# A change to a kernel

A Trainium2 kernel in raw Bass. Each change is traced through the code before it is run; then its result is given, and at the end why.

## The inputs

From the reference program:

~~~python
kernel_name = 'mk_conv_preact_d1_conv_nchw128_r4_0f927a'
~~~

The reference program's inputs, by name, type and shape:

~~~text
x: float32 [2, 32, 64, 64]
L0_conv_e0b0c1: float32 [32, 32, 3, 3]
L0_conv_e0b0c2: float32 [32, 32, 3, 3]
L0_conv_e0b1c1: float32 [32, 32, 3, 3]
L0_conv_e0b1c2: float32 [32, 32, 3, 3]
L0_conv_e1b0c1: float32 [32, 32, 3, 3]
L0_conv_e1b0c2: float32 [32, 32, 3, 3]
L0_conv_e1b0ds: float32 [32, 32, 1, 1]
L0_conv_e1b1c1: float32 [32, 32, 3, 3]
L0_conv_e1b1c2: float32 [32, 32, 3, 3]
L0_conv_e2b0c1: float32 [32, 32, 3, 3]
L0_conv_e2b0c2: float32 [32, 32, 3, 3]
L0_conv_e2b0ds: float32 [32, 32, 1, 1]
L0_conv_e2b1c1: float32 [32, 32, 3, 3]
L0_conv_e2b1c2: float32 [32, 32, 3, 3]
L0_conv_dec0w: float32 [32, 32, 2, 2]
L0_conv_dec1w: float32 [32, 32, 2, 2]
~~~

## The kernel

This version passes the check below. Parts that the changes do not touch are left out, as marked.

~~~python
from contextlib import ExitStack
from concourse import mybir
F32 = mybir.dt.float32
F32R = mybir.dt.float32r
BF16 = mybir.dt.bfloat16
ACT = mybir.ActivationFunctionType
ALU = mybir.AluOpType
IMAGES, CH, SIDE = 2, 32, 64
P = 4 * CH
BLOCKS = [SIDE // 2, SIDE // 4, SIDE // 8]
FRONT = [2, 2, 1]
EVEN_ROWS = [f + b + 1 for f, b in zip(FRONT, BLOCKS)]
EVEN_COLS = [38, 22, 12]
ODD_ROWS = [b + 1 for b in BLOCKS]
ODD_COLS = [BLOCKS[0] + 1, BLOCKS[1] + 1, BLOCKS[2] + 2]
FLAT_PITCH = BLOCKS[0] + 1
FLAT = (BLOCKS[0] + 2) * FLAT_PITCH + 2
ODD0_PITCH = 36
PITCH_1 = BLOCKS[1] + 1
FLAT_1 = (BLOCKS[1] + 2) * PITCH_1 + 2
RUN_1 = ODD_ROWS[1] * PITCH_1 + 1
EARLY_RUN = 8 * PITCH_1
ODD1_PITCH = BLOCKS[1] + 2
BN_SCALE = float(1.0 / (1.0 + 0.001) ** 0.5)
GN_EPS = 1e-5
BANK = 512
BANKS = 8
STATS = 6
STATS_ROWS = [(0, 10), (10, 12), (22, 10)]
VALUES = STATS * len(STATS_ROWS)
NORM_ROWS = [(0, 12), (12, 20)]
LOW_ROWS = [(12, 11), (23, 9)]
WARM_UP = [22, 14]
FILL = 2
DEC0_BANKS = [4, 5, 6, 7]
BY_ACT = {3, 7}
RAW_SLOTS = 4
RELU_SLOTS = 4
WEIGHTS = [
    ("e0b0c1", 4, 1.0), ("e0b0c2", 4, BN_SCALE ** 2), ("e0b1c1", 4, BN_SCALE), ("e0b1c2", 4, BN_SCALE),
    ("e1b0c1", 7, BN_SCALE), ("e1b0c2", 4, BN_SCALE), ("e1b0ds", 1, BN_SCALE),
    ("e1b1c1", 4, BN_SCALE), ("e1b1c2", 4, BN_SCALE),
    ("e2b0c1", 7, BN_SCALE), ("e2b0c2", 4, BN_SCALE), ("e2b0ds", 1, BN_SCALE),
    ("e2b1c1", 4, BN_SCALE), ("e2b1c2", 4, BN_SCALE),
    ("dec0w", 4, BN_SCALE), ("dec1w", 4, BN_SCALE ** 3),
]
STAGE_NAMES = [w[0] for w in WEIGHTS if not w[0].endswith("ds")]
STAGE = {name: s for s, name in enumerate(STAGE_NAMES)}
W_INDEX = {name: k for k, (name, _, _) in enumerate(WEIGHTS)}
WHOLE = [(1, 1), (1, 2), (2, 1), (2, 2), (0, 0)]
SIDES = [(0, 0, 2 * CH, 2 * CH, (0, 1)), (0, 2 * CH, 2 * CH, 2 * CH, (0, 2)),
         (1, 0, CH, CH, (1, 0)), (1, CH, 3 * CH, CH, (1, 0)),
         (1, 2 * CH, CH, CH, (2, 0)), (1, 3 * CH, 3 * CH, CH, (2, 0))]
SIDES_BY_ACT = {(1, 0): 2, (1, 1): 2, (2, 0): 3, (2, 1): 2}
class Stage:
    def __init__(self, name, kind, level, rows, residual=None, shortcut=None):
        self.name, self.kind, self.level, self.rows = name, kind, level, rows
        self.residual, self.shortcut = residual, shortcut
        self.together = level == 2 or kind in ("dec0", "dec1")
        self.direct = level > 0
        self.from_bank = self.direct and kind == "even"
        if kind in ("dec0", "dec1"):
            self.total = 2 if kind == "dec0" else 8
            return
        self.total = ODD_ROWS[level] if kind in ("odd", "down") else BLOCKS[level]
STAGES = [
    Stage("e0b0c1", "odd", 0, 11),
    Stage("e0b0c2", "even", 0, 16, residual="normed"),
    Stage("e0b1c1", "odd", 0, 11),
    Stage("e0b1c2", "even", 0, 16, residual="block0"),
    Stage("e1b0c1", "down", 1, 17),
    Stage("e1b0c2", "even", 1, 16, shortcut="e1b0ds"),
    Stage("e1b1c1", "odd", 1, 17),
    Stage("e1b1c2", "even", 1, 16, shortcut="identity"),
    Stage("e2b0c1", "down", 2, 9),
    Stage("e2b0c2", "even", 2, 8, shortcut="e2b0ds"),
    Stage("e2b1c1", "odd", 2, 9),
    Stage("e2b1c2", "even", 2, 8, shortcut="identity"),
    Stage("dec0w", "dec0", 1, 1),
    Stage("dec1w", "dec1", 0, 1),
]
RELU_WIDTH = STAGES[0].rows * ODD_COLS[0] + 1
class Piece:
    def __init__(self, stage, index, images, row, rows):
        self.stage, self.index, self.images, self.row, self.rows = stage, index, images, row, rows
def cut_pieces():
    pieces = []
    for s, stage in enumerate(STAGES):
        for images in [range(IMAGES)] if stage.together else [range(i, i + 1) for i in range(IMAGES)]:
            for row in range(0, stage.total, stage.rows):
                pieces.append(Piece(s, len(pieces), images, row, min(stage.rows, stage.total - row)))
    return pieces
PIECES = cut_pieces()
def last_piece(stage, images, last_row):
    return max(p.index for p in PIECES if p.stage == stage and p.images[0] <= images[-1]
               and images[0] <= p.images[-1] and p.row <= last_row)
def last_row_read(piece):
    stage = STAGES[piece.stage]
    end = piece.row + piece.rows - 1
    if stage.kind == "odd":
        return min(end, BLOCKS[stage.level] - 1)
    if stage.kind == "down":
        return min(2 * end, BLOCKS[stage.level - 1] - 1)
    if stage.kind == "even":
        return end + 1
    return BLOCKS[2] - 1 if stage.kind == "dec0" else piece.row // 4
def build(nc, x, consts, weights, out):
    ctx = ExitStack()
    with ctx:
        def sb(name, shape, dt=F32):
            return ctx.enter_context(nc.sbuf_tensor(name, shape, dt))
        def sem(name):
            return ctx.enter_context(nc.semaphore(name))
        x_sb = sb("x_sb", [P, IMAGES, 32, 32])
        normed = sb("normed", [P, IMAGES, 32, 32])
        block0 = sb("block0", [P, IMAGES, 32, 32])
        skip0 = sb("skip0", [P, 8, IMAGES, 2, 8, 8])
        skip1 = sb("skip1", [P, 2, 2, 2, IMAGES, 8, 8], F32R)
        result = sb("result", [P, 8, IMAGES * 2 * 64])
        split0 = sb("split0", [P, 2, IMAGES, 2, 2, FLAT_1], F32R)
        even = [None] + [sb(f"even{v}", [P, 2, IMAGES, EVEN_ROWS[v], EVEN_COLS[v]], F32R) for v in (1, 2)]
        odd0 = sb("odd0", [P, 2, IMAGES, ODD_ROWS[0], ODD0_PITCH], F32R)
        flat1 = odd0[:].rearrange("p h i r c -> p (h i r c)")[:, 0:2 * IMAGES * FLAT_1].rearrange(
            "p (h i n) -> p h i n", h=2, i=IMAGES)
        odd2 = sb("odd2", [P, 2, IMAGES, ODD_ROWS[2], ODD_COLS[2]], F32R)
        corner2 = sb("corner2", [P, 2, IMAGES, BLOCKS[2], BLOCKS[2]], F32R)
        odd1_size, corner1_size = 2 * IMAGES * ODD_ROWS[1] * ODD1_PITCH, 2 * IMAGES * BLOCKS[1] ** 2
        shared = sb("shared", [P, 3 * odd1_size + corner1_size], F32R)
        flat0 = shared[:, 0:2 * IMAGES * FLAT].rearrange("p (h i n) -> p h i n", h=2, i=IMAGES)
        sides_1 = shared[:, 0:4 * IMAGES * RUN_1].rearrange("p (s h i n) -> p s h i n", s=2, h=2, i=IMAGES)
        odd1 = shared[:, 2 * odd1_size:3 * odd1_size].rearrange("p (h i r c) -> p h i r c", h=2, i=IMAGES,
                                                                r=ODD_ROWS[1])
        corner1 = shared[:, 3 * odd1_size:3 * odd1_size + corner1_size].rearrange(
            "p (h i r c) -> p h i r c", h=2, i=IMAGES, r=BLOCKS[1])
        odd = [odd0[:, :, :, :, 0:ODD_COLS[0]], odd1[:, :, :, :, 0:ODD_COLS[1]], odd2[:]]
        corner = [corner1, corner2[:]]
        sides_flat = shared[:, 0:8 * ODD_ROWS[2] * ODD_COLS[2]]
        sides = [None, sides_1, sides_flat.rearrange("p (s h i r c) -> p s h i r c", s=2, h=2, i=IMAGES,
                                                     r=ODD_ROWS[2])]
        up = shared[:, 3 * odd1_size:3 * odd1_size + corner1_size].rearrange("p (h q n) -> p h q n", h=2, q=2)
        inside = [sb(f"inside{v}", [P, IMAGES if v == 2 else 1, ODD_ROWS[v], ODD_COLS[v]]) for v in range(3)]
        zeros = sb("zeros", [P, BANK // 2], BF16)
        relu = sb("relu", [P, RELU_SLOTS, RELU_WIDTH])
        raw = sb("raw", [P, RAW_SLOTS, max(m for _, m, _ in WEIGHTS), P])
        w_sb = [sb(f"w_{n}", [P, 2, m, P], F32R) for n, m, _ in WEIGHTS]
        same_channel = sb("same_channel", [P, P])
        quad_mask = sb("quad_mask", [P, 4])[:]
        eye_r = sb("eye_r", [P, P], F32R)
        stats = sb("stats", [P, IMAGES, VALUES])
        moments = sb("moments", [P, IMAGES, 2])
        eps4 = sb("eps4", [P, 2])
        scratch = sb("scratch", [P, IMAGES, 8])
        psum = ctx.enter_context(nc.psum_tensor("psum", [P, BANKS, BANK], F32))
        const_loaded = sem("const_loaded")
        eye_loaded = sem("eye_loaded")
        x_loaded = [[sem(f"x_loaded{i}_{h}") for h in range(len(STATS_ROWS))] for i in range(IMAGES)]
        w_loaded = [sem(f"w_loaded_{n}") for n, _, _ in WEIGHTS]
        zeros_set = sem("zeros_set")
        eye_ready = sem("eye_ready")
        ground_set = sem("ground_set")
        norm_step = sem("norm_step")
        stats_spread = sem("stats_spread")
        stats_summed = sem("stats_summed")
        moments_ready = sem("moments_ready")
        deviation = sem("deviation")
        scale_ready = sem("scale_ready")
        norm_ready = sem("norm_ready")
        norm_hi_first = sem("norm_hi_first")
        norm_hi = sem("norm_hi")
        norm_lo_first = sem("norm_lo_first")
        norm_lo = sem("norm_lo")
        w_hi = sem("w_hi")
        w_lo_first = sem("w_lo_first")
        w_lo = sem("w_lo")
        summed = sem("summed")
        relu_ready = sem("relu_ready")
        hi_ready = sem("hi_ready")
        lo_ready = sem("lo_ready")
        lo_kept = sem("lo_kept")
        hi_direct = sem("hi_direct")
        lo_direct = sem("lo_direct")
        dec0_summed = sem("dec0_summed")
        up_hi = sem("up_hi")
        up_lo = sem("up_lo")
        last_summed = sem("last_summed")
        corner_by_dve = sem("corner_by_dve")
        sides_by_act = sem("sides_by_act")
        sides_by_dve = sem("sides_by_dve")
        corner_ready = sem("corner_ready")
        skip1_ready = sem("skip1_ready")
        skip0_scaled = sem("skip0_scaled")
        skip0_added = sem("skip0_added")
        skip0_ready = sem("skip0_ready")
        result_relu = sem("result_relu")
        result_added = sem("result_added")
        result_ready = sem("result_ready")
        stored = sem("stored")
        def wait_w_lo(engine, k):
            if k == 0:
                engine.wait_ge(w_lo_first, 1)
            else:
                engine.wait_ge(w_lo, k)
        def even_inside(level, half, images, row, rows):
            f, b = FRONT[level], BLOCKS[level]
            at = even[level][:, half, images[0]:images[-1] + 1, f + row:f + row + rows, f:f + b]
            return at if len(images) > 1 else at[:, 0]
        def flat_inside(half, images, row, rows):
            start = (row + 1) * FLAT_PITCH + 1
            lines = flat0[:, half, images[0], start:start + rows * FLAT_PITCH]
            return lines.rearrange("p (r c) -> p r c", c=FLAT_PITCH)[:, :, 0:BLOCKS[0]]
        def plane_inside(half, image, i, j, row=0, rows=BLOCKS[1], start=0, count=P):
            first = (row + 1) * PITCH_1 + 1
            lines = split0[start:start + count, half, image, i, j, first:first + rows * PITCH_1]
            return lines.rearrange("p (r c) -> p r c", c=PITCH_1)[:, :, 0:BLOCKS[1]]
        def planes_inside(half, image, i, row, rows):
            first = (row + 1) * PITCH_1 + 1
            lines = split0[:, half, image, i, :, first:first + rows * PITCH_1]
            return lines.rearrange("p j (r c) -> p j r c", c=PITCH_1)[:, :, :, 0:BLOCKS[1]]
        def flat1_inside(half, image):
            lines = flat1[:, half, image, PITCH_1 + 1:PITCH_1 + 1 + BLOCKS[1] * PITCH_1]
            return lines.rearrange("p (r c) -> p r c", c=PITCH_1)[:, :, 0:BLOCKS[1]]
        def made_by(piece, half):
            stage = STAGES[piece.stage]
            if stage.direct:
                return lo_direct if half else hi_direct
            if half == 0:
                return hi_ready
            return lo_ready if stage.residual is None else lo_kept
        def wait_half(engine, index, half):
            signal = made_by(PIECES[index], half)
            engine.wait_ge(signal, sum(made_by(p, half) is signal for p in PIECES[:index + 1]))
        def wait_relu(engine, index):
            if STAGES[PIECES[index].stage].from_bank:
                wait_half(engine, index, 1)
            else:
                engine.wait_ge(relu_ready, sum(not STAGES[p.stage].from_bank for p in PIECES[:index + 1]))
        def bank_of(piece):
            return psum[:, piece.index % BANKS, :]
        def blocks_in(flat, piece):
            stage = STAGES[piece.stage]
            cols = ODD_COLS[stage.level] if stage.kind in ("odd", "down") else BLOCKS[stage.level]
            count = len(piece.images)
            if count == 1:
                return flat[:, 0:piece.rows * cols].rearrange("p (r c) -> p r c", c=cols)
            return flat[:, 0:count * piece.rows * cols].rearrange("p (i r c) -> p i r c", i=count, c=cols)
        def fp32_of(piece):
            if STAGES[piece.stage].residual is not None:
                return block0[:, piece.images[0], piece.row:piece.row + piece.rows, :]
            return blocks_in(relu[:, piece.index % RELU_SLOTS, :], piece)
        def split_of(piece, half):
            stage = STAGES[piece.stage]
            if stage.kind in ("odd", "down"):
                at = odd[stage.level][:, half, piece.images[0]:piece.images[-1] + 1,
                                      piece.row:piece.row + piece.rows, :]
                return at if len(piece.images) > 1 else at[:, 0]
            if stage.name == "e0b0c2":
                return flat_inside(half, piece.images, piece.row, piece.rows)
            if stage.name == "e1b0c2":
                return flat1_inside(half, piece.images[0])
            return even_inside(stage.level, half, piece.images, piece.row, piece.rows)
        def dec0_sums(row):
            return psum[:, DEC0_BANKS[2 * row]:DEC0_BANKS[2 * row] + 2, 0:128]
        def up_half(half, row):
            return up[:, half, row].rearrange("p (j n) -> p j n", j=2)
        def last_bank(n):
            return psum[:, n, 0:256]
        def skip0_of(n):
            return skip0[:, n].rearrange("p i j a b -> p (i j a b)")
        def side_copy(level, image, copy, run=(0, RUN_1)):
            side, to, start, count, (sy, sx) = copy
            f = FRONT[level - 1] - 2
            if level == 1:
                first = sy // 2 * PITCH_1 + sx // 2
                source = split0[start:start + count, :, image, sy % 2, sx % 2, first + run[0]:first + run[1]]
                return sides[level][to:to + count, side, :, image, run[0]:run[1]], source.bitcast(F32)
            else:
                source = even[level - 1][start:start + count, :, image, f + sy:f + sy + 2 * ODD_ROWS[level] - 1:2,
                                         f + sx:f + sx + 2 * ODD_COLS[level] - 1:2]
            return sides[level][to:to + count, side, :, image], source.bitcast(F32)
        def corner_copy(level, image, q):
            f, b, i, j = FRONT[level - 1], BLOCKS[level - 1], q // 2, q % 2
            if level == 1:
                first = PITCH_1 + 1
                source = split0[0:CH, :, image, i, j, first:first + BLOCKS[1] * PITCH_1].rearrange(
                    "p h (r c) -> p h r c", c=PITCH_1)[:, :, :, 0:BLOCKS[1]]
            else:
                source = even[level - 1][0:CH, :, image, f + i:f + b:2, f + j:f + b:2]
            return corner[level - 1][CH * q:CH * q + CH, :, image], source.bitcast(F32)
        def source_of_level(level, image):
            return last_piece(STAGE["e0b1c2" if level == 1 else "e1b1c2"], [image], BLOCKS[level - 1] - 1)
        LEVEL0 = [p for p in PIECES if STAGES[p.stage].level == 0 and STAGES[p.stage].kind != "dec1"]
        LAST = [p for p in PIECES if STAGES[p.stage].kind == "dec1"]
        DEC0 = [p for p in PIECES if STAGES[p.stage].kind == "dec0"]
        spare = result[:].rearrange("p n c -> p (n c)")
        eye = spare[:, 4 * P:5 * P]
        spread = spare[:, 5 * P:5 * P + IMAGES * 4 * VALUES].rearrange("p (i q s) -> p i q s", i=IMAGES, q=4)
        block = ctx.enter_context(nc.Block())
        @block.sync
        def _(sp):
            def load_x(image):
                for n, (row, rows) in enumerate(STATS_ROWS):
                    sp.dma_start(x_sb[:, image, row:row + rows, :],
                                 x[:, image, row:row + rows, :]).then_inc(x_loaded[image][n], 16)
            load_x(0)
            sp.dma_start(same_channel[:], consts[:, 0:P]).then_inc(const_loaded, 16)
            for k, (name, products, _) in enumerate(WEIGHTS):
                if k >= RAW_SLOTS:
                    wait_w_lo(sp, k - RAW_SLOTS)
                sp.dma_start(raw[:, k % RAW_SLOTS, 0:products, :], weights[k][:]).then_inc(w_loaded[k], 16)
                if k == 0:
                    load_x(1)
                if k == 1:
                    sp.dma_start(eye, consts[:, P + 4:]).then_inc(eye_loaded, 16)
            stores = [(0, 1), (1, 1), (2, 2), (4, 2), (6, 2)]
            for first, count in stores:
                done = range(first + count)
                sp.wait_ge(result_ready, len([n for n in done if n not in BY_ACT]))
                if any(n in BY_ACT for n in done):
                    sp.wait_ge(result_added, len([n for n in done if n in BY_ACT]))
                sp.dma_start(out[:, first:first + count], result[:, first:first + count]).then_inc(stored, 16)
            sp.wait_ge(stored, 16 * len(stores))
        @block.gpsimd
        def _(pool):
            first = FLAT_PITCH + 1
            every = flat0.bitcast(F32).rearrange("p h i n -> p (h i) n")
            pool.memset(every[:, :, 0:first], 0.0)
            pool.memset(every[:, :, BLOCKS[0] * FLAT_PITCH + first - 1:], 0.0)
            pool.memset(every[:, :, first - 1 + FLAT_PITCH:BLOCKS[0] * FLAT_PITCH + 1:FLAT_PITCH],
                        0.0).then_inc(zeros_set, 1)
            def ground_1(lines):
                pool.memset(lines[:, :, 0:PITCH_1 + 1], 0.0)
                pool.memset(lines[:, :, (BLOCKS[1] + 1) * PITCH_1:], 0.0)
                pool.memset(lines[:, :, 2 * PITCH_1:(BLOCKS[1] + 1) * PITCH_1:PITCH_1], 0.0).then_inc(zeros_set, 1)
            ground_1(split0[:].bitcast(F32).rearrange("p h i a b n -> p (h i a b) n"))
            for v in (1, 2):
                f, b = FRONT[v], BLOCKS[v]
                maps = even[v][:].bitcast(F32).rearrange("p h i r c -> p (h i) r c")
                pool.memset(maps[:, :, 0:f, :], 0.0)
                pool.memset(maps[:, :, f + b:, :], 0.0)
                pool.memset(maps[:, :, f:f + b, 0:f], 0.0)
                pool.memset(maps[:, :, f:f + b, f + b:], 0.0).then_inc(zeros_set, 1)
            for image in range(IMAGES):
                pool.wait_ge(norm_ready, 2 * image + 2)
                pool.wait_ge(norm_hi, image + 1)
                for row, rows in LOW_ROWS:
                    pool.tensor_tensor(flat_inside(1, [image], row, rows), normed[:, image, row:row + rows, :],
                                       flat_inside(0, [image], row, rows).bitcast(F32),
                                       ALU.subtract).then_inc(norm_lo, 1)
            for piece in LEVEL0:
                if STAGES[piece.stage].residual is None:
                    wait_half(pool, piece.index, 0)
                    pool.tensor_tensor(split_of(piece, 1), fp32_of(piece), split_of(piece, 0).bitcast(F32),
                                       ALU.subtract).then_inc(lo_ready, 1)
            pool.wait_ge(summed, last_piece(STAGE["e0b1c2"], range(IMAGES), BLOCKS[0] - 1) + 1)
            ground_1(flat1.bitcast(F32).rearrange("p h i n -> p (h i) n"))
            wait_half(pool, last_piece(STAGE["e1b0c1"], range(IMAGES), 0), 1)
            for image in range(IMAGES):
                pool.wait_ge(skip0_scaled, image + 1)
                pool.tensor_tensor(normed[:, image], normed[:, image], x_sb[:, image], ALU.add).then_inc(skip0_added, 1)
            wait_half(pool, source_of_level(2, IMAGES - 1), 1)
            pool.wait_ge(corner_by_dve, 1)
            for i in range(2):
                for j in range(2):
                    first = FRONT[1]
                    source = even[1][:, :, :, first + i:first + BLOCKS[1]:2, first + j:first + BLOCKS[1]:2]
                    last = pool.tensor_copy(skip1[:, :, i, j], source.bitcast(F32))
                last.then_inc(skip1_ready, 1)
            for count, n in enumerate(sorted(BY_ACT)):
                pool.wait_ge(skip0_ready, IMAGES)
                pool.wait_ge(result_relu, count + 1)
                pool.tensor_tensor(result[:, n], result[:, n], skip0_of(n), ALU.add).then_inc(result_added, 1)
        @block.scalar
        def _(act):
            def weights_hi(k):
                _, products, scale = WEIGHTS[k]
                act.wait_ge(w_loaded[k], 16)
                act.activation(w_sb[k][:, 0], raw[:, k % RAW_SLOTS, 0:products, :], ACT.Copy,
                               scale=scale).then_inc(w_hi, 1)
            def gather_corners(level, image, quadrants=range(4)):
                for q in quadrants:
                    last = act.activation(*corner_copy(level, image, q), ACT.Copy)
                if quadrants[-1] == 3:
                    last.then_inc(corner_ready, 1)
            def gather_sides(level, image):
                wait_half(act, source_of_level(level, image), 1)
                for copy in SIDES[:SIDES_BY_ACT[level, image]]:
                    target, source = side_copy(level, image, copy)
                    last = act.activation(target, source, ACT.Copy)
                last.then_inc(sides_by_act, 1)
            act.wait_ge(ground_set, 1)
            act.activation(scratch[:, 0, 7:8], eps4[:, 0:1], ACT.Sqrt)
            for image in range(IMAGES):
                act.wait_ge(moments_ready, image + 1)
                act.activation(scratch[:, image, 0:1], moments[:, image, 1:2], ACT.Sqrt,
                               bias=eps4[:, 0:1], scale=4.0).then_inc(deviation, 1)
                if image == 0:
                    weights_hi(0)
                    act.wait_ge(zeros_set, 1)
                act.wait_ge(scale_ready, image + 1)
                row, rows = NORM_ROWS[1]
                act.activation(flat_inside(0, [image], row, rows), x_sb[:, image, row:row + rows, :],
                               ACT.Identity, bias=scratch[:, image, 6:7],
                               scale=scratch[:, image, 5:6]).then_inc(norm_hi, 1)
            act.wait_ge(eye_loaded, 16)
            act.activation(eye_r[:], eye, ACT.Copy).then_inc(eye_ready, 1)
            for piece in LEVEL0:
                wait_relu(act, piece.index)
                if STAGES[piece.stage].name == "e0b1c2":
                    for i in range(2):
                        last = act.activation(planes_inside(0, piece.images[0], i, piece.row // 2, piece.rows // 2),
                                              fp32_of(piece)[:, i::2].rearrange("p r (c b) -> p b r c", b=2), ACT.Relu)
                    last.then_inc(hi_ready, 1)
                else:
                    act.activation(split_of(piece, 0), fp32_of(piece), ACT.Relu).then_inc(hi_ready, 1)
                if piece.index + 1 < len(WEIGHTS):
                    weights_hi(piece.index + 1)
                if piece is LEVEL0[-3]:
                    gather_sides(1, 0)
                if piece is LEVEL0[-2]:
                    gather_corners(1, 0)
            def scale_skip0(image):
                act.activation(normed[:, image], block0[:, image], ACT.Relu, scale=BN_SCALE).then_inc(skip0_scaled, 1)
            wait_half(act, LEVEL0[-2].index, 1)
            for copy in SIDES[:SIDES_BY_ACT[1, 1]] + SIDES[-1:]:
                act.activation(*side_copy(1, 1, copy, (0, EARLY_RUN)), ACT.Copy)
            wait_half(act, LEVEL0[-1].index, 1)
            for copy in SIDES[:SIDES_BY_ACT[1, 1]]:
                last = act.activation(*side_copy(1, 1, copy, (EARLY_RUN, RUN_1)), ACT.Copy)
            last.then_inc(sides_by_act, 1)
            scale_skip0(0)
            gather_corners(1, 1)
            scale_skip0(1)
            gather_sides(2, 0)
            gather_corners(2, 0)
            gather_sides(2, 1)
            gather_corners(2, 1, range(3, 4))
            for image in range(IMAGES):
                act.wait_ge(skip0_added, image + 1)
                for q in range(4):
                    for i in range(2):
                        row = 2 * i + q // 2
                        source = normed[:, image, row::4, q % 2::2].rearrange("p a (b j) -> p a j b", j=2)
                        target = skip0[:, 4 * i + q, image].rearrange("p j a b -> p a j b")
                        last = act.activation(target, source, ACT.Copy)
                last.then_inc(skip0_ready, 1)
            for row in range(2):
                act.wait_ge(dec0_summed, row + 1)
                act.activation(up_half(0, row), dec0_sums(row), ACT.Relu).then_inc(up_hi, 1)
            for n in sorted(BY_ACT):
                act.wait_ge(last_summed, n // 4 + 1)
                act.activation(result[:, n], last_bank(n), ACT.Relu).then_inc(result_relu, 1)
        @block.vector
        def _(dve):
            steps = [0]
            def step(instruction):
                steps[0] += 1
                instruction.then_inc(norm_step, 1)
                dve.wait_ge(norm_step, steps[0])
            def weights_lo(k):
                _, products, scale = WEIGHTS[k]
                dve.wait_ge(w_hi, k + 1)
                dve.scalar_tensor_tensor(out=w_sb[k][:, 1], in0=raw[:, k % RAW_SLOTS, 0:products, :], scalar=scale,
                                         in1=w_sb[k][:, 0].bitcast(F32), op0=ALU.mult,
                                         op1=ALU.subtract).then_inc(w_lo, 1)
            def add_stats(image):
                for n, (row, rows) in enumerate(STATS_ROWS):
                    dve.wait_ge(x_loaded[image][n], 16)
                    last = dve.bn_stats(stats[:, image, STATS * n:STATS * (n + 1)], x_sb[:, image, row:row + rows, :])
                step(last)
                dve.tensor_tensor(spread[:, image], stats[:, image].unsqueeze(1).to_broadcast([P, 4, VALUES]),
                                  quad_mask.unsqueeze(2).to_broadcast([P, 4, VALUES]),
                                  ALU.mult).then_inc(stats_spread, 1)
            def norm_rows(image, part):
                row, rows = NORM_ROWS[part]
                dve.tensor_scalar(normed[:, image, row:row + rows, :], x_sb[:, image, row:row + rows, :],
                                  moments[:, image, 0:1], scratch[:, image, 5:6], ALU.subtract,
                                  ALU.mult).then_inc(norm_ready, 1)
            def norm(image):
                dve.wait_ge(stats_summed, image + 1)
                dve.bn_aggr(moments[:, image], psum[:, BANKS - 1, 0:4 * VALUES]).then_inc(moments_ready, 1)
                mean, s = moments[:, image, 0:1], scratch[:, image]
                dve.wait_ge(moments_ready, image + 1)
                step(dve.tensor_scalar(s[:, 1:2], moments[:, image, 1:2], 4.0, 4.0 * GN_EPS, ALU.mult, ALU.add))
                dve.reciprocal(s[:, 3:4], s[:, 1:2]).then_inc(norm_step, 1)
                steps[0] += 1
                dve.wait_ge(deviation, image + 1)
                step(dve.reciprocal(s[:, 2:3], s[:, 0:1]))
                step(dve.scalar_tensor_tensor(out=s[:, 5:6], in0=s[:, 3:4], scalar=s[:, 0:1], in1=s[:, 2:3],
                                              op0=ALU.mult, op1=ALU.add))
                if image == 0:
                    dve.wait_ge(zeros_set, 1)
                row, rows = NORM_ROWS[0]
                dve.tensor_scalar(flat_inside(0, [image], row, rows), x_sb[:, image, row:row + rows, :], mean,
                                  s[:, 5:6], ALU.subtract, ALU.mult).then_inc(norm_hi_first, 1)
                dve.tensor_scalar(s[:, 6:7], s[:, 5:6], mean, -1.0, ALU.mult, ALU.mult).then_inc(scale_ready, 1)
                if image == 0:
                    dve.wait_ge(w_hi, 1)
                    dve.tensor_tensor(w_sb[0][:, 1], raw[:, 0, 0:4, :], w_sb[0][:, 0].bitcast(F32),
                                      ALU.subtract).then_inc(w_lo_first, 1)
            def norm_lo_rows(image):
                row, rows = NORM_ROWS[0]
                norm_rows(image, 0)
                dve.wait_ge(norm_ready, image * len(NORM_ROWS) + 1)
                dve.wait_ge(norm_hi_first, image + 1)
                dve.tensor_tensor(flat_inside(1, [image], row, rows), normed[:, image, row:row + rows, :],
                                  flat_inside(0, [image], row, rows).bitcast(F32),
                                  ALU.subtract).then_inc(norm_lo_first, 1)
                norm_rows(image, 1)
            dve.memset(zeros[:], 0.0)
            dve.memset(quad_mask, 0.0)
            dve.memset(eps4[:], 4.0 * GN_EPS).then_inc(ground_set, 1)
            def masks(levels):
                for v in levels:
                    last = dve.memset(inside[v][:], 1.0)
                step(last)
                for v in levels:
                    b = BLOCKS[v]
                    for m in range(IMAGES if v == 2 else 1):
                        mask = inside[v][:, m]
                        dve.memset(mask[0:64, 0, 0:b + 1], 0.0)
                        dve.memset(mask[64:128, b, 0:b + 1], 0.0)
                        if ODD_COLS[v] > b + 1:
                            dve.memset(mask[:, :, b + 1:], 0.0)
                        for i in range(2):
                            dve.memset(mask[64 * i:64 * i + 32, 1 - i:b + 1 - i, 0:1], 0.0)
                            last = dve.memset(mask[64 * i + 32:64 * i + 64, 1 - i:b + 1 - i, b:b + 1], 0.0)
                step(last)
            def side_copies(level, image, first, count):
                for copy in SIDES[first:first + count]:
                    last = dve.tensor_copy(*side_copy(level, image, copy))
                if first + count == len(SIDES):
                    last.then_inc(sides_by_dve, 1)
            def side_starts():
                wait_half(dve, LEVEL0[-2].index, 1)
                first = SIDES_BY_ACT[1, 1]
                for copy in SIDES[first:-1]:
                    dve.tensor_copy(*side_copy(1, 1, copy, (0, EARLY_RUN)))
            def side_rests():
                first = SIDES_BY_ACT[1, 1]
                for copy in SIDES[first:]:
                    last = dve.tensor_copy(*side_copy(1, 1, copy, (EARLY_RUN, RUN_1)))
                last.then_inc(sides_by_dve, 1)
            masks([0])
            for q in range(4):
                last = dve.memset(quad_mask[CH * q:CH * q + CH, q:q + 1], 1.0)
            step(last)
            add_stats(0)
            norm(0)
            add_stats(1)
            norm_lo_rows(0)
            norm(1)
            norm_lo_rows(1)
            for piece in PIECES[:DEC0[0].index]:
                stage = STAGES[piece.stage]
                image, rows = piece.images[0], slice(piece.row, piece.row + piece.rows)
                dve.wait_ge(summed, piece.index + 1)
                sums = blocks_in(bank_of(piece), piece)
                if stage.residual is None and not stage.from_bank and piece.index >= RELU_SLOTS:
                    before = PIECES[piece.index - RELU_SLOTS]
                    wait_half(dve, before.index, 1)
                if stage.kind in ("odd", "down"):
                    mask = inside[stage.level][:] if len(piece.images) > 1 else inside[stage.level][:, 0, rows, :]
                for target, signal in ([(split_of(piece, 0), hi_direct)] if stage.direct else []) + \
                        ([] if stage.from_bank else [(fp32_of(piece), relu_ready)]):
                    if stage.kind in ("odd", "down"):
                        last = dve.scalar_tensor_tensor(out=target, in0=sums, scalar=0.0, in1=mask,
                                                        op0=ALU.max, op1=ALU.mult)
                    elif stage.residual == "normed":
                        dve.wait_ge(norm_ready, 2 * image + 2)
                        last = dve.tensor_tensor(target, normed[:, image, rows, :], sums, ALU.add)
# ... lines 571 to 613 left out
                elif piece is LEVEL0[-1]:
                    wait_half(dve, piece.index, 1)
                    side_rests()
                elif piece.index in (source_of_level(level, image) for level in (1, 2)) and piece is not LEVEL0[-3]:
                    wait_half(dve, piece.index, 1)
                    first = SIDES_BY_ACT[stage.level + 1, image]
                    side_copies(stage.level + 1, image, first, len(SIDES) - first)
                    if stage.level == 1 and image == 1:
                        for q in range(3):
                            last = dve.tensor_copy(*corner_copy(2, 1, q))
# ... lines 624 to 630 left out
            for n in range(8):
                if n in BY_ACT:
                    continue
                dve.wait_ge(last_summed, n // 4 + 1)
                dve.scalar_tensor_tensor(out=result[:, n], in0=last_bank(n), scalar=0.0, in1=skip0_of(n),
                                         op0=ALU.max, op1=ALU.add).then_inc(result_ready, 1)
        @block.tensor
        def _(pe):
            def products(target, terms, first=True, final=True, skip=False):
                for n, (w, moving) in enumerate(terms):
                    last = pe.matmul(target, w, moving, start=(first and n == 0),
                                     stop=(final and n == len(terms) - 1), skip_group_check=skip)
                return last
            def wait_source(piece, half):
                last = last_row_read(piece)
                if piece.stage == 0:
                    second = last >= NORM_ROWS[1][0]
                    pe.wait_ge(norm_lo_first if half else norm_hi_first, piece.images[0] + 1)
                    if second and half:
                        pe.wait_ge(norm_lo, 2 * piece.images[0] + (1 if last < sum(LOW_ROWS[0]) else 2))
                    elif second:
                        pe.wait_ge(norm_hi, piece.images[0] + 1)
                else:
                    wait_half(pe, last_piece(piece.stage - 1, piece.images, last), half)
            def sum_stats(image):
                pe.wait_ge(stats_spread, image + 1)
                pe.wait_ge(const_loaded, 16)
                pe.matmul(psum[:, BANKS - 1, 0:4 * VALUES], same_channel[:, 0:P],
                          spread[:, image].rearrange("p q s -> p (q s)"),
                          start=True, stop=True).then_inc(stats_summed, 1)
            def warm_up(count, bank=BANKS - 2):
                for _ in range(count):
                    pe.matmul(psum[:, bank, 0:256], zeros[:, 0:P], zeros[:, 0:256], start=True, stop=True)
            def dec1_round(row, part, moving, first=False, final=False):
                w = w_sb[W_INDEX["dec1w"]]
                for q in range(4):
                    lines = slice(CH * q, CH * q + CH)
                    last = pe.matmul(last_bank(4 * row + q), w[lines, part, q],
                                     moving[lines, row].rearrange("p (j i n) -> p i j n", j=2, i=IMAGES),
                                     start=first, stop=final, skip_group_check=True)
                return last
            skip_flat = skip1[:].rearrange("p h r j i a b -> p h r (j i a b)")
            skip_rounds = [(0, 0), (1, 0), (0, 1)]
            def skip_round(row, n):
                part, half = skip_rounds[n]
                dec1_round(row, part, skip_flat[:, half], first=(n == 0))
# ... lines 677 to 681 left out
            for piece in PIECES[:DEC0[0].index]:
# ... lines 683 to 694 left out
                flat_columns = piece.rows * FLAT_PITCH + piece.rows * FLAT_PITCH % 2
                if stage.kind == "odd" and level == 0:
                    target = bank_of(piece)[:, 0:flat_columns]
                elif stage.kind in ("odd", "down") and level == 1:
                    target = bank_of(piece)[:, 0:RUN_1]
                terms = []
                if stage.shortcut == "identity":
                    if piece.row == 0 and level == 1:
                        pe.wait_ge(eye_ready, 1)
                    terms = [(eye_r[:], flat1_inside(half, images[0]) if level == 1 else
                              even_inside(level, half, images, piece.row, piece.rows)) for half in range(2)]
                elif stage.shortcut is not None:
# ... lines 707 to 717 left out
                    if level == 2:
                        pe.wait_ge(*corners)
                shortcut_last = stage.shortcut is not None and stage.shortcut != "identity" and level == 1
                started = len(terms) > 0 and not shortcut_last
                if started:
                    products(target, terms, final=False)
# ... lines 724 to 729 left out
                def moving(half, s):
# ... lines 731 to 734 left out
                    if stage.name == "e1b1c1":
                        first = s // shifts * PITCH_1 + s % shifts
                        return flat1[:, half, images[0], first:first + RUN_1]
                    if stage.kind == "odd" and level == 0:
                        start = (piece.row + s // shifts) * FLAT_PITCH + s % shifts
                        return flat0[:, half, images[0], start:start + flat_columns]
# ... lines 741 to 757 left out
                if stage.kind == "down":
                    whole = [[moving(half, shifts * sy + sx) for sy, sx in WHOLE] for half in range(2)]
                    if level == 2:
                        for image in images:
                            wait_half(pe, source_of_level(2, image), 0)
                            for n, m in enumerate(whole[0]):
                                pe.matmul(target[:, image], w[:, 0, n], m[:, image], start=(image == 0 and n == 0),
                                          stop=False, skip_group_check=True)
                        wait_w_lo(pe, k)
# ... lines 767 to 785 left out
                    products(target, terms, first=False, skip=level == 2).then_inc(summed, 1)
                    continue
                wait_source(piece, 0)
                products(target, [(w[:, 0, s], moving(0, s)) for s in range(shifts ** 2)],
# ... lines 790 to 793 left out
                if piece.index == 0:
                    target_0, low_terms_0 = target, low_terms
                    continue
                if piece.index == 1:
                    sum_stats(1)
                    target_1, low_terms_1 = target, low_terms
                    continue
                if piece.index == 2:
                    wait_source(PIECES[0], 1)
# ... lines 803 to 813 left out
            def dec0_round(quadrants, part, moving, first=False, final=False):
                for q in quadrants:
                    lines = slice(CH * q, CH * q + CH)
                    last = pe.matmul(psum[:, DEC0_BANKS[q], 0:128], w[lines, part, q], moving[lines],
                                     start=first, stop=final, skip_group_check=True)
                return last
# ... lines 820 to 845 left out
def blocks_of(image_map):
    n, c, h, w = image_map.shape
    return image_map.reshape(n, c, h // 2, 2, w // 2, 2).transpose(3, 5, 1, 0, 2, 4).reshape(4 * c, n, h // 2, w // 2)
def conv_blocks(w, stride):
    import numpy as np
    shifts = stride + 1
    packed = np.zeros((2, 2, w.shape[1], shifts, shifts, 2, 2, w.shape[0]), w.dtype)
    for i, s, o in np.ndindex(2, shifts, 2):
        dy = 2 * s + i - stride * o - (stride - 1)
        for j, t, p in np.ndindex(2, shifts, 2):
            dx = 2 * t + j - stride * p - (stride - 1)
            if 0 <= dy < 3 and 0 <= dx < 3:
                packed[i, j, :, s, t, o, p, :] = w[:, :, dy, dx].T
    return packed.reshape(4 * w.shape[1], shifts * shifts, 4 * w.shape[0])
def pack_sides(packed):
    import numpy as np
    whole = [packed[:, 3 * sy + sx] for sy, sx in WHOLE]
    pairs = np.zeros((P, 2, P), packed.dtype)
    for side, to, start, count, (sy, sx) in SIDES:
        pairs[to:to + count, side] = packed[start:start + count, 3 * sy + sx]
    return np.concatenate([np.stack(whole, 1), pairs], 1)
def shortcut_blocks(w):
    import numpy as np
    packed = np.zeros((4, w.shape[1], 1, 4, w.shape[0]), w.dtype)
    for q in range(4):
        packed[q, :, 0, q, :] = w[:, :, 0, 0].T
    return packed.reshape(4 * w.shape[1], 1, 4 * w.shape[0])
def deconv_blocks(w):
    import numpy as np
    packed = np.zeros((4, w.shape[0], 4, 4 * w.shape[1]), w.dtype)
    for q in range(4):
        packed[q, :, q, :] = w.transpose(0, 2, 3, 1).reshape(w.shape[0], -1)
    return packed.reshape(4 * w.shape[0], 4, 4 * w.shape[1])
def kernel(**inputs):
# ... lines 880 to 901 left out
    ap = {n: nc.dram_tensor(n, a.shape, F32, kind="ExternalInput").ap() for n, a in arrays.items()}
    out = nc.dram_tensor("out", (P, 8, IMAGES * 2 * 64), F32, kind="ExternalOutput").ap()
# ... lines 904 to 908 left out
~~~

## The check

Each version is built for the chip and then run in the instruction-level simulator with its race detector on. The run must end, and the outputs must be finite and agree with the reference within bounds. A version can fail by a data race, a semaphore race, a deadlock, NaN or inf, wrong values, a read of memory that it has not written, or a refusal by the build. The simulator fills memory that was never written with NaN and refuses most reads of bytes that still belong to an earlier tile. The race detector takes semaphore waits and drains, with what follows from them, as order. Queue order serves between TensorE's matmuls and transposes, except in the row-tile case below; on another engine it does not order a compute instruction's write after an earlier compute instruction's read, whatever the distance. It also counts as data races, when nothing orders them, two engines on one PSUM bank and 32-partition quadrant, reads included; two matmuls from different row tiles of one tiling mode into one bank and quadrant; and two Pool instructions in which different Q7 cores both read or both write the same 16 partitions, the cores being counted from each operand's start partition. A wait on an engine's compute instruction covers its earlier compute instructions. Most reads of SBUF or PSUM bytes last written under another tensor's name are refused, padding included.

## Change 1, to the kernel above

~~~diff
--- before.py
+++ after.py
@@ -26,7 +26,8 @@
 BANK = 512
 BANKS = 8
 STATS = 6
-STATS_ROWS = [(0, 10), (10, 12), (22, 10)]
+STATS_ROWS = [(0, 6), (6, 13), (19, 13)]
+BY_ACT_QUEUE = 1
 VALUES = STATS * len(STATS_ROWS)
 NORM_ROWS = [(0, 12), (12, 20)]
 LOW_ROWS = [(12, 11), (23, 9)]
@@ -146,6 +147,7 @@
         same_channel = sb("same_channel", [P, P])
         quad_mask = sb("quad_mask", [P, 4])[:]
         eye_r = sb("eye_r", [P, P], F32R)
+        touched = sb("touched", [P, 2])
         stats = sb("stats", [P, IMAGES, VALUES])
         moments = sb("moments", [P, IMAGES, 2])
         eps4 = sb("eps4", [P, 2])
@@ -155,6 +157,7 @@
         eye_loaded = sem("eye_loaded")
         x_loaded = [[sem(f"x_loaded{i}_{h}") for h in range(len(STATS_ROWS))] for i in range(IMAGES)]
         w_loaded = [sem(f"w_loaded_{n}") for n, _, _ in WEIGHTS]
+        w_touched = sem("w_touched")
         zeros_set = sem("zeros_set")
         eye_ready = sem("eye_ready")
         ground_set = sem("ground_set")
@@ -299,6 +302,8 @@
         def _(sp):
             def load_x(image):
                 for n, (row, rows) in enumerate(STATS_ROWS):
+                    if image == 0 and n == BY_ACT_QUEUE:
+                        continue
                     sp.dma_start(x_sb[:, image, row:row + rows, :],
                                  x[:, image, row:row + rows, :]).then_inc(x_loaded[image][n], 16)
             load_x(0)
@@ -387,6 +392,10 @@
                     target, source = side_copy(level, image, copy)
                     last = act.activation(target, source, ACT.Copy)
                 last.then_inc(sides_by_act, 1)
+            row, rows = STATS_ROWS[BY_ACT_QUEUE]
+            act.dma_start(x_sb[:, 0, row:row + rows, :],
+                          x[:, 0, row:row + rows, :]).then_inc(x_loaded[0][BY_ACT_QUEUE], 16)
+            act.dma_start(touched[:], weights[0][:, 0, 0:2]).then_inc(w_touched, 16)
             act.wait_ge(ground_set, 1)
             act.activation(scratch[:, 0, 7:8], eps4[:, 0:1], ACT.Sqrt)
             for image in range(IMAGES):
~~~

### Trace

1. Hunks in order.
   - Hunk 1: `STATS_ROWS` becomes `[(0, 6), (6, 13), (19, 13)]`, and `BY_ACT_QUEUE = 1` is new.
   - Hunk 2: SBUF tensor `touched`, [P, 2] fp32.
   - Hunk 3: semaphore `w_touched`.
   - Hunk 4: `load_x(0)` on SP skips chunk 1.
   - Hunk 5: ACT issues two DMAs before its first wait. One loads `x_sb` rows 6 to 18 of image 0 and adds 16 to `x_loaded[0][1]`. The other loads `weights[0][:, 0, 0:2]` into `touched` and adds 16 to `w_touched`.

2. Do the chunks tile the image? 0..5, 6..18 and 19..31 give 6 + 13 + 13 = 32 rows, with no gap and no overlap. `len(STATS_ROWS)` is still 3, so `VALUES` is 18. `stats` is [P, 2, 18], `spread` takes 2*4*18 = 144 columns from 640 in `spare`, and the stats matmul writes 72 columns. All of these shapes stand.

3. Is the statistic still right with unequal chunks? `bn_stats` gets 192, 416 and 416 elements. Old chunks were 320, 384 and 320, so sizes were already unequal, and the six values written per chunk go through `bn_aggr` as before. The largest chunk grew from 384 to 416, which stays below a 512-element bank-sized row. The Trainium skill does not say what the input limit of `bn_stats` is. All three chunks have an even element count, and each writes `STATS * n : STATS * (n + 1)`: 0..5, 6..11, 12..17. The mask spread then copies whole groups of 18, and no chunk length appears as a constant in the printed normalisation.

4. Does each `x_loaded` semaphore reach 16 exactly once?
   - Image 0, n=0: SP. n=1: SP takes `continue`, ACT supplies it. n=2: SP.
   - Image 1: the condition `image == 0` is false, so SP loads n=0, 1 and 2.

   Six semaphores have one DMA each, so no wait can be met by another DMA's partial increments. DVE waits for 16 on each before its `bn_stats`, and the Trainium skill's DMA page says the full 16 means the data has landed, SP and ACT queues alike.

5. Who else reads rows 6 to 18 of image 0? `norm_rows` and the first-half `flat_inside` write run on DVE, after its own three waits. ACT reads `x_sb` rows 12..31 after `moments_ready` and `scale_ready`, both incremented by DVE instructions behind those waits. ACT being the issuer gives no order by itself, but the chain DMA, DVE wait, `scale_ready`, ACT wait does. Pool's add of `x_sb` waits on `skip0_scaled`, far downstream of it. Nothing before the DMA writes `x_sb`. Closed.

6. Can ACT's early position deadlock? Neither DMA has a wait in front. The following `act.wait_ge(ground_set, 1)` needs only DVE memsets, and DVE reaches `add_stats(0)` without ACT. The ACT queue then proceeds to `moments_ready`, for which DVE needs chunk 1, already issued. No cycle arises.

7. Is the second DMA legal? SP copies `weights[k][:]` to `raw[:, slot, 0:products, :]`, so `weights[0]` is [P, 4, P]. Index `[:, 0, 0:2]` gives [P, 2], matching `touched[:]`, both fp32 with no cast, and the last dimension is contiguous. The slowest dimension is 128, so k is 16. Small 8-byte runs are slow but allowed. SP reads the same DRAM concurrently, but read against read is no race.

8. Does anything depend on `touched`? No printed line reads it and its name is its own, so neither NaN fill nor a race follows. `w_touched` has no wait, hence no wait that a wrong increment could meet. Could an unawaited DMA outlive the kernel? It is issued at the very start, and the long chain to `stored` follows. The order is not formally stated, but nothing touches those bytes afterward.

9. Python names: `row, rows` are assigned in the ACT body before the image loop, which reassigns them from `NORM_ROWS[1]`. `weights_hi`, `gather_corners` and `gather_sides` do not use them. `BY_ACT_QUEUE` is distinct from `BY_ACT`.

10. Space: the five 8192-byte maps total 40960. `w_sb` is 65536, `split0` 19712, `odd0` 19008, `shared` 18784 and `raw` 14336. The rest comes to 29008, so before the change the sum is 207344 bytes. Adding 8 gives 207352 against about 208 KiB, leaving about 5 KiB. Roughly 70 semaphores stand against the 256 on the core, of which some are reserved.

11. Left-out lines (kernel body, parts of the DVE and PE streams) are not guessed at. The riskiest new access is ACT's DMA into `x_sb` rows 6..18, closed by `dve.wait_ge(x_loaded[image][n], 16)` and then `scale_ready`. A small doubt stays with the never-awaited `w_touched`. The forecast is a pass.

Verdict before the run: it passes the check (chance of passing: 90 in 100).

### Result

The version failed with a semaphore race.

~~~text
SemaphoreRace: The program ends on core 0 but no engine of the core is ordered after these semaphore increments. Wait for each on core 0 before the program ends (a plain Pool drain also waits for Pool's own DMAs):
  semaphore $124 w_touched: Activation (I-173) (incremented it to 16)
~~~

## Trying a fix

The message names one semaphore, `w_touched` ($124), raised to 16 on Activation's queue. The change brings it in with `act.dma_start(touched[:], weights[0][:, 0, 0:2]).then_inc(w_touched, 16)`, and no printed line waits for it. Step 8 noticed the missing wait but took the long chain to `stored` as enough. That chain orders only its own DMAs: the `x_loaded[0][1]` load from the same ACT queue is awaited by DVE, yet its completion does not cover the later `touched` load. A repair can supply a wait for the full 16 on some engine before the end. SP's closing wait for `stored` is a fitting place, because it leaves the early touch unblocked. All six `x_loaded` semaphores are already awaited in `add_stats`, so no other new increment is loose.

~~~diff
--- before.py
+++ after.py
@@ -325,4 +325,5 @@
                 sp.dma_start(out[:, first:first + count], result[:, first:first + count]).then_inc(stored, 16)
             sp.wait_ge(stored, 16 * len(stores))
+            sp.wait_ge(w_touched, 16)
         @block.gpsimd
         def _(pool):
~~~

SP now ends only after `w_touched` reaches 16, which orders an engine after the one increment in the message. The count is exact: one DMA adds 16, and nothing else adds to it. ACT issues it before any wait, so the new wait cannot close a cycle. No space is added. The chunk rows still total 32, and their waits stand. The remaining risk is a fault in numerics or left-out lines that this message hid, and it looks small. Chance of passing: 95 in 100.

The patched version passed the check.

The run confirms that one wait for 16 was all that this check still asked for; the patched version was not run on a chip. The patch cures the fault: SP now passes its last line only after the `touched` load has landed. It keeps the ACT queue's loads and the new chunks, and gives up no overlap among the printed lines. A wait at the end of ACT's body would serve as well.

## Why change 1 failed

The rule comes from the message: a DMA's increment, like this one, must be ordered before some engine's progress by the program's end. The DMA skill page adds that only the full 16 on a DMA's own semaphore means landed. Before the change, the printed loads and stores each had such a wait, the stores through SP's closing line.

On a chip, harm is unclear and not run. The DMA is issued at the start, nothing reads `touched`, and it has very likely landed long before the last store. Nothing guarantees that, though, and the skill page wants a DMA semaphore at 0 on first use, which an increment arriving after the end could spoil for a later run.

The trace in hindsight. Step 8 had the right line and closed it wrongly. It says "`w_touched` has no wait, hence no wait that a wrong increment could meet", taking a semaphore race to need a wait. The check as printed names a semaphore race without defining it, and the message shows that it also covers a DMA's increment that no engine is ordered after when the program ends; one with no wait at all, as here, is the plainest such case.

The step then asked whether the DMA could outlive the kernel, admitted "The order is not formally stated", and still let it go. Elapsed time orders nothing. The printed code shows the contrast: SP ends with `sp.wait_ge(stored, 16 * len(stores))`, a wait whose only task is completion before the end, and the patched version sets its new wait right after it. Step 11 named the doubt again and weighed it as small.

The recounts in steps 2, 3 and 10 hold: 32 rows, 192/416/416 elements, 207352 bytes.

To carry over. When a change adds a DMA's semaphore increment, look for what orders some engine after it before the program ends, even if nobody reads the data. For a DMA that can be a wait for its full count or, by the message, a plain Pool drain where Pool issued the DMA. A long chain of other work that is not itself ordered after the increment does not stand in for it.
